# A change to a kernel

A Trainium2 kernel in raw Bass. Each change is traced through the code before it is run; then its result is given, and at the end why.

## The inputs

The reference program's inputs, by name, type and shape:

~~~text
x: float32 [2, 512, 128]
itok_B_6_14: int32 [2]
condB_theta: float32 [2]
condB_phi: float32 [2]
L0_cond_ln_g: float32 [128]
L0_cond_ln_b: float32 [128]
L0_cond_subj_emb: float32 [32, 64]
L0_cond_hyp_w1: float32 [64, 128]
L0_cond_hyp_b1: float32 [128]
L0_cond_hyp_w2: float32 [128, 128]
L0_cond_hyp_b2: float32 [128]
L0_cond_sty_w1: float32 [128, 64]
L0_cond_sty_b1: float32 [64]
L0_cond_sty_w2: float32 [64, 256]
L0_cond_sty_b2: float32 [256]
L0_cond_router_w: float32 [128, 8]
L0_cond_exp_w1: float32 [8, 128, 512]
L0_cond_exp_b1: float32 [8, 512]
L0_cond_exp_w2: float32 [8, 512, 128]
L0_cond_exp_b2: float32 [8, 128]
~~~

## The kernel

This version passes the check below.

~~~python
import math
from contextlib import ExitStack
import concourse.bass as bass
from concourse import mybir
ALU = mybir.AluOpType
ACT = mybir.ActivationFunctionType
AX_X = mybir.AxisListType.X
F32 = mybir.dt.float32
F32R = mybir.dt.float32r
I32 = mybir.dt.int32
P = 128
B = 2
T = 512
TT = T // P
E = 8
FF = 512
DT = 3
FC = FF // P
S = 32
SE = 64
SH = 128
UE = B * FC
UP = 2 * UE
GP = 2 * B
PAIRS = E // 2
GROUPS = E * B
LEAD = 3
NZ = 4
NO = 4
NR = 2
NT = 4
SPLIT_AT = 4
WARM_UP = 7
LOGITS_AT = 6
ROUTE_AT = 4
EXP_AT = ROUTE_AT + 1
COMBINE_T_AT = 12
SINES_AT = 0
FIRST_WEIGHED = {15: 0, 16: 1, 18: 2, 20: 3}
ACT_HIGHS = (5, 7, 9, 11)
POOL_LOWS = (2, 4, 6, 8)
DVE_FROM = 6
WEIGH_AT = 2
LN_EPS = 1e-5
TIME_EPS = 1e-8
GAMMA_EPS = 1e-8
ROUND = 1.5 * 2.0 ** 23
PI_BELOW = 3.1415925
TWO_PI_HIGH = 6.28125
TWO_PI_LOW = 2 * math.pi - TWO_PI_HIGH
PACK = {}
for _name, _rows, _cols in (
        ("subj_emb", S, SE), ("hyp_w1", SE, SH), ("hyp_b1", SH, 1), ("hyp_b2", SH, 1), ("ln_g", P, 1), ("ln_b", P, 1),
        ("sty_b1", SH // 2, 1), ("sty_b2", P, 2), ("router_w", P, E), ("exp_b1", P, E * FC), ("exp_b2", P, E),
        ("hyp_w2", SH, SH), ("sty_w1", SH, SH // 2), ("sty_w2", SH // 2, 2 * P)):
    _start = max((s + c for _, s, c in PACK.values()), default=0)
    PACK[_name] = (_rows, _start, _cols)
PACK_FIRST = PACK["hyp_w2"][1]
PACK_COLS = max(s + c for _, s, c in PACK.values())
def unit_parts(k, first):
    if first:
        return k // FC % 2, k // UE, k % FC
    return k // UE, k // FC % B, k % FC
def highs_by_act(i, k, first):
    return UP // 2 * i + k // 2 + 1 + (sum(u <= k for u in ACT_HIGHS) if first else len(ACT_HIGHS))
def highs_by_dve(i, k, first):
    return UP // 2 * i + (k + 1) // 2 - (sum(u <= k for u in ACT_HIGHS) if first else len(ACT_HIGHS))
def lows_by_dve(i, k, first):
    return UP * i + k + 1 - (sum(u <= k for u in POOL_LOWS) if first else len(POOL_LOWS))
def conditioned_experts_kernel(nc, x_tokens, x_features, subject_ids, theta, phi, params, exp_w, out):
    ctx = ExitStack()
    with ctx:
        def sb(name, shape, dtype=F32):
            return ctx.enter_context(nc.sbuf_tensor(name, shape, dtype))
        def sem(name):
            return ctx.enter_context(nc.semaphore(name))
        x_tok = sb("x_tok", [P, B * TT, P])
        xn_tok = sb("xn_tok", [P, B * TT, P])
        w_raw = sb("w_raw", [P, E, 2 * FF])
        w_hi = [sb(f"w_hi{i}", [P, 2 * FF], F32R) for i in range(2)]
        w_lo = [sb(f"w_lo{i}", [P, 2 * FF], F32R) for i in range(2)]
        b1_now = [sb(f"b1_now{i}", [P, FC]) for i in range(2)]
        h_all = sb("h_all", [P, B, T])
        h_hi = sb("h_hi", [P, B, T], F32R)
        h_lo = sb("h_lo", [P, B, T], F32R)
        hid = [sb(f"hid{i}", [P, T]) for i in range(NR)]
        hid_hi = [sb(f"hid_hi{i}", [P, T], F32R) for i in range(NZ)]
        hid_lo = [sb(f"hid_lo{i}", [P, T], F32R) for i in range(NZ)]
        weighted = [sb(f"weighted{i}", [P, T]) for i in range(NT)]
        y_sum = sb("y_sum", [P, B, T])
        combine_all = sb("combine_all", [P, E, B * T])
        out_tok = sb("out_tok", [P, B, T])
        packed = sb("packed", [P, PACK_COLS])
        def param(name):
            rows, start, cols = PACK[name]
            return packed[0:rows, start:start + cols]
        b1_cols = param("exp_b1")
        b2_cols = param("exp_b2")
        ln_g, ln_b = param("ln_g"), param("ln_b")
        ids = sb("ids", [S, B], I32)
        ids_f = sb("ids_f", [S, B])
        onehot = sb("onehot", [S, B])
        emb_t = sb("emb_t", [SE, B])
        hyp_1 = sb("hyp_1", [SH, B])
        hyp_2 = sb("hyp_2", [SH, B])
        sty_1 = sb("sty_1", [SH // 2, B])
        gamma = sb("gamma", [P, B])
        beta = sb("beta", [P, B])
        soft = sb("soft", [P, 4 * B])
        stats = sb("stats", [P, B * TT, 6])
        mean_var = sb("mean_var", [P, B * TT, 2])
        tok_s = sb("tok_s", [P, B, 8, TT])
        VAR, LN, SEED, SQUARE, HALF_VAR, SQUARE_VAR, RSTD, SHIFT = range(8)
        t_stats = sb("t_stats", [P, B, 6])
        t_mv = sb("t_mv", [P, B, 2])
        t_s = sb("t_s", [P, B, 12])
        SCALE, BIAS, MEAN, WIDTH, OFFSET = 7, 8, 9, 10, 11
        g_squared = sb("g_squared", [P, 2])
        eps = sb("eps", [P, 2])
        part = sb("part", [P, 2], I32)
        part_f = sb("part_f", [P, 4])
        part_odd = sb("part_odd", [P, 1], I32)
        rank_i = sb("rank_i", [P, B * TT, E], I32)
        rank = sb("rank", [P, B * TT, E])
        ident = sb("ident", [P, P])
        above = sb("above", [P, P])
        below = sb("below", [P, P])
        angles = sb("angles", [P, 2, B])
        ang = sb("ang", [P, 12, B])
        rot = sb("rot", [P, B, P])
        rot_t = sb("rot_t", [P, 3, P])
        r3 = [P, B * TT, E]
        shifted = sb("shifted", r3)
        e_prob = sb("e_prob", r3)
        prob = sb("prob", r3)
        pick = sb("pick", r3)
        mask1 = sb("mask1", r3)
        rest = sb("rest", r3)
        mask2 = sb("mask2", r3)
        gates = sb("gates", r3)
        combine = sb("combine", [P, E, B * TT])
        red = sb("red", [P, 10, B * TT])
        combine_t = sb("combine_t", [E * B * TT, P])
        combine_dram = nc.dram_tensor("combine_dram", (E, B * T), F32, kind="Internal").ap()
        z_ps = [ctx.enter_context(nc.psum_tensor(f"z_ps{i}", [P, T], F32)) for i in range(NZ)]
        o_ps = [ctx.enter_context(nc.psum_tensor(f"o_ps{i}", [P, T], F32)) for i in range(NO)]
        xn_t = [o_ps[0], o_ps[1]]
        small_ps = z_ps[2]
        logits_ps = o_ps[2]
        combine_ps = o_ps[3]
        final_ps = [[o_ps[0], o_ps[1]], [z_ps[0], z_ps[1]]]
        eps_ready = sem("eps_ready")
        x_loaded = [sem(f"x_loaded{b}") for b in range(B)]
        subject_loaded = sem("subject_loaded")
        params_loaded = sem("params_loaded")
        params2_loaded = sem("params2_loaded")
        y_init = sem("y_init")
        angles_loaded = sem("angles_loaded")
        w_first_loaded = sem("w_first_loaded")
        w_second_loaded = sem("w_second_loaded")
        w_rest_loaded = sem("w_rest_loaded")
        combine_stored = sem("combine_stored")
        cb_loaded = [sem(f"cb_loaded{q}") for q in range(GP)]
        cb_second_pair_loaded = sem("cb_second_pair_loaded")
        cb_rest_loaded = sem("cb_rest_loaded")
        out_stored = sem("out_stored")
        consts_ready = sem("consts_ready")
        onehot_step = sem("onehot_step")
        subject_mm = sem("subject_mm")
        subject_act = sem("subject_act")
        soft_step = sem("soft_step")
        style_ready = sem("style_ready")
        tok_mean_var = sem("tok_mean_var")
        g_ready = sem("g_ready")
        tok_seed = sem("tok_seed")
        tok_rstd = sem("tok_rstd")
        xn_by_dve = sem("xn_by_dve")
        xn_by_act = sem("xn_by_act")
        xn_t_ready = sem("xn_t_ready")
        t_mean_var = sem("t_mean_var")
        t_seed = sem("t_seed")
        affine_ready = sem("affine_ready")
        h_ready = sem("h_ready")
        h_hi_ready = sem("h_hi_ready")
        h_lo_ready = sem("h_lo_ready")
        logits_ready = sem("logits_ready")
        shifted_ready = sem("shifted_ready")
        e_prob_ready = sem("e_prob_ready")
        rank_ready = sem("rank_ready")
        combine_ready = sem("combine_ready")
        combine_t_ps = sem("combine_t_ps")
        combine_t_ready = sem("combine_t_ready")
        angles_ready = sem("angles_ready")
        sines_ready = sem("sines_ready")
        masks_ready = sem("masks_ready")
        pool_step = sem("pool_step")
        rot_ready = sem("rot_ready")
        dve_step = sem("dve_step")
        w_hi_ready = sem("w_hi_ready")
        w_hi_by_pool = sem("w_hi_by_pool")
        w_lo_ready = sem("w_lo_ready")
        z_ready = sem("z_ready")
        hid_ready = sem("hid_ready")
        hi_by_act = sem("hi_by_act")
        hi_by_dve = sem("hi_by_dve")
        lo_by_dve = sem("lo_by_dve")
        lo_by_pool = sem("lo_by_pool")
        unit_done = sem("unit_done")
        weighted_ready = sem("weighted_ready")
        y_added = sem("y_added")
        final_ready = sem("final_ready")
        out_by_act = sem("out_by_act")
        out_by_dve = sem("out_by_dve")
        b1_copied = sem("b1_copied")
        block = ctx.enter_context(nc.Block())
        HALF = T // 2
        @block.sync
        def _(sp):
            def load_x(b):
                sp.dma_start(x_tok[:, b * TT:(b + 1) * TT, :], x_tokens[:, b]).then_inc(x_loaded[b], 16)
            def load_w(e, loaded):
                sp.dma_start(w_raw[:, e, :], exp_w[e]).then_inc(loaded, 16)
            load_x(0)
            sp.dma_start(ids[:, :], subject_ids.rearrange("(o b) -> o b", o=1).to_broadcast([S, B]))\
                .then_inc(subject_loaded, 16)
            sp.dma_start(packed[:, 0:PACK_FIRST], params[:, 0:PACK_FIRST]).then_inc(params_loaded, 16)
            load_x(1)
            sp.dma_start(packed[:, PACK_FIRST:], params[:, PACK_FIRST:]).then_inc(params2_loaded, 16)
            load_w(0, w_first_loaded)
            load_w(1, w_second_loaded)
            sp.dma_start(y_sum[:, :, :], x_features).then_inc(y_init, 16)
            for e in range(2, E):
                load_w(e, w_rest_loaded)
            sp.wait_ge(combine_t_ready, 1)
            sp.dma_start(combine_dram.rearrange("e (j p) -> (e j) p", p=P), combine_t[:, :]).then_inc(combine_stored, 16)
            sp.wait_ge(combine_stored, 16)
            def load_combine(e, tokens, loaded):
                sp.dma_start(combine_all[:, e, tokens],
                             combine_dram[e:e + 1, tokens].to_broadcast([P, tokens.stop - tokens.start]))\
                    .then_inc(loaded, 16)
            load_combine(0, slice(0, T), cb_loaded[0])
            load_combine(1, slice(0, T), cb_loaded[1])
            load_combine(0, slice(T, B * T), cb_loaded[2])
            load_combine(1, slice(T, B * T), cb_loaded[3])
            for e in range(2, E):
                load_combine(e, slice(0, B * T), cb_second_pair_loaded if e < 4 else cb_rest_loaded)
            for b in range(B):
                sp.wait_ge(out_by_act, b + 1)
                sp.dma_start(out[:, b, 0:HALF], out_tok[:, b, 0:HALF]).then_inc(out_stored, 16)
            sp.wait_ge(out_stored, 2 * B * 16)
        @block.gpsimd
        def _(pool):
            nc.gpsimd.iota(part[:, 0:1], [[0, 1]], base=0, channel_multiplier=1).then_inc(consts_ready, 1)
            nc.gpsimd.memset(ident[:, :], 0.0).then_inc(consts_ready, 1)
            pool.wait_ge(consts_ready, 2)
            nc.gpsimd.affine_select(out=ident[:, :], in_=ident[:, :], compare_op=ALU.not_equal, fill=1.0,
                                    base=0, pattern=[[-1, P]], channel_multiplier=1).then_inc(consts_ready, 1)
            nc.gpsimd.tensor_copy(part_f[:, 0:1], part[:, 0:1]).then_inc(consts_ready, 1)
            nc.gpsimd.memset(eps[:, 0:1], LN_EPS).then_inc(eps_ready, 1)
            nc.gpsimd.memset(eps[:, 1:2], TIME_EPS).then_inc(eps_ready, 1)
            pool.wait_ge(subject_loaded, 16)
            nc.gpsimd.tensor_scalar(ids_f[:, :], ids[:, :], float(S - 1), 0.0, ALU.min, ALU.max)\
                .then_inc(onehot_step, 1)
            pool.wait_ge(onehot_step, 1)
            pool.wait_ge(consts_ready, 4)
            nc.gpsimd.tensor_scalar(onehot[:, :], ids_f[:, :], part_f[0:S, 0:1], None, ALU.is_equal)\
                .then_inc(onehot_step, 1)
            for n, a in enumerate((theta, phi)):
                pool.dma_start(angles[:, n, :], a.rearrange("(o b) -> o b", o=1).to_broadcast([P, B]))\
                    .then_inc(angles_loaded, 16)
            nc.gpsimd.iota(rank_i[:, :, :], [[0, B * TT], [-1, E]], base=E, channel_multiplier=0)\
                .then_inc(consts_ready, 1)
            pool.wait_ge(consts_ready, 5)
            nc.gpsimd.tensor_copy(rank[:, :, :], rank_i[:, :, :]).then_inc(rank_ready, 1)
            for m in (above, below):
                nc.gpsimd.memset(m[:, :], 0.0).then_inc(consts_ready, 1)
            for n, (m, base) in enumerate(((above, 1), (below, -1))):
                pool.wait_ge(consts_ready, 6 + n)
                nc.gpsimd.affine_select(out=m[:, :], in_=m[:, :], compare_op=ALU.not_equal, fill=1.0,
                                        base=base, pattern=[[-1, P]], channel_multiplier=1)\
                    .then_inc(consts_ready, 1)
            def split_low(i, k, half):
                cols = slice(half * FF, (half + 1) * FF)
                if not isinstance(i, int) or i > 0 or k == 2:
                    pool.wait_ge(w_hi_ready, 4 * i + 2 * k + half - 1)
                elif k == 0:
                    pool.wait_ge(w_hi_ready, half + 1)
                else:
                    pool.wait_ge(w_hi_by_pool, half + 1)
                nc.gpsimd.tensor_tensor(w_lo[k % 2][:, cols], w_raw[:, 2 * i + k, cols],
                                        w_hi[k % 2][:, cols].bitcast(F32), ALU.subtract)\
                    .then_inc(w_lo_ready, 1)
            done = [0]
            def settle(ins):
                done[0] += 1
                ins.then_inc(pool_step, 1)
                pool.wait_ge(pool_step, done[0])
            def sine_arguments():
                tt, ts = nc.gpsimd.tensor_tensor, nc.gpsimd.tensor_scalar
                pool.wait_ge(angles_loaded, 32)
                pool.wait_ge(masks_ready, 2)
                settle(ts(ang[:, 0, :], angles[:, 0, :], part_f[:, 2:3], None, ALU.mult))
                settle(ts(ang[:, 1, :], angles[:, 1, :], part_f[:, 1:2], None, ALU.mult))
                settle(tt(ang[:, 2, :], ang[:, 0, :], ang[:, 1, :], ALU.add))
                settle(ts(ang[:, 3, :], ang[:, 2, :], 1 / (2 * math.pi), ROUND, ALU.mult, ALU.add))
                settle(ts(ang[:, 4, :], ang[:, 3, :], -ROUND, None, ALU.add))
                settle(ts(ang[:, 5, :], ang[:, 4, :], -TWO_PI_HIGH, None, ALU.mult))
                settle(tt(ang[:, 6, :], ang[:, 2, :], ang[:, 5, :], ALU.add))
                settle(ts(ang[:, 5, :], ang[:, 4, :], -TWO_PI_LOW, None, ALU.mult))
                settle(tt(ang[:, 7, :], ang[:, 6, :], ang[:, 5, :], ALU.add))
                settle(ts(ang[:, 8, :], ang[:, 7, :], PI_BELOW, -PI_BELOW, ALU.min, ALU.max))
                settle(ts(ang[:, 7, :], ang[:, 8, :], 0.0, 2.0, ALU.max, ALU.mult))
                settle(tt(ang[:, 6, :], ang[:, 7, :], ang[:, 8, :], ALU.subtract))
                ts(ang[:, 9, :], ang[:, 6, :], -1.0, math.pi / 2, ALU.mult, ALU.add).then_inc(angles_ready, 1)
            def rotation(b):
                tt, ts = nc.gpsimd.tensor_tensor, nc.gpsimd.tensor_scalar
                pool.wait_ge(sines_ready, 2)
                settle(ts(ang[:, 0, :], ang[:, 10, :], part_f[:, 3:4], None, ALU.mult))
                settle(tt(ang[:, 1, :], ang[:, 0, :], ang[:, 10, :], ALU.subtract))
                for n, (m, c) in enumerate(((ident, 11), (below, 0), (above, 1))):
                    settle(ts(rot_t[:, n, :], m[:, :], ang[:, c, b:b + 1], None, ALU.mult))
                settle(tt(rot_t[:, 0, :], rot_t[:, 0, :], rot_t[:, 1, :], ALU.add))
                tt(rot[:, b, :], rot_t[:, 0, :], rot_t[:, 2, :], ALU.add).then_inc(rot_ready, 1)
                pool.wait_ge(rot_ready, b + 1)
            def add_group(i, q, first=False):
                pool.wait_ge(weighted_ready, GP * i + q + 1)
                b = q // 2 if first else q % B
                if first and q % 2 == 0:
                    pool.wait_ge(y_init, 16)
                elif first:
                    pool.wait_ge(y_added, q)
                else:
                    pool.wait_ge(y_added, GP * i + q - B + 1)
                nc.gpsimd.tensor_tensor(y_sum[:, b, :], y_sum[:, b, :], weighted[q % NT][:, :], ALU.add)\
                    .then_inc(y_added, 1)
            def copy_high(half):
                cols = slice(half * FF, (half + 1) * FF)
                nc.gpsimd.tensor_copy(w_hi[1][:, cols], w_raw[:, 1, cols]).then_inc(w_hi_by_pool, 1)
            split_low(0, 0, 0)
            pool.wait_ge(w_second_loaded, 16)
            copy_high(0)
            split_low(0, 0, 1)
            split_low(0, 1, 0)
            copy_high(1)
            split_low(0, 1, 1)
            for k in POOL_LOWS:
                pool.wait_ge(hid_ready, k + 1)
                if k >= NZ:
                    pool.wait_ge(unit_done, k - NZ + 1)
                nc.gpsimd.tensor_tensor(hid_lo[k % NZ][:, :], hid[k % NR][:, :],
                                        hid_hi[k % NZ][:, :].bitcast(F32), ALU.subtract).then_inc(lo_by_pool, 1)
            split_low(0, 2, 0)
            sine_arguments()
            split_low(0, 2, 1)
            for q in range(GP - 1):
                add_group(0, q, first=True)
            pool.wait_ge(y_added, GP - 1)
            with pool.Fori(1, PAIRS - 1) as i:
                split_low(i, 1, 0)
                add_group(i, -1)
                split_low(i, 1, 1)
                add_group(i, 0)
                add_group(i, 1)
                split_low(i, 2, 0)
                split_low(i, 2, 1)
                add_group(i, 2)
            rotation(0)
            split_low(PAIRS - 1, 1, 0)
            add_group(PAIRS - 1, -1)
            split_low(PAIRS - 1, 1, 1)
            rotation(1)
            for q in range(GP - 1):
                add_group(PAIRS - 1, q)
        @block.scalar
        def _(act):
            nc.scalar.preload_act_table_set("natural_log_exp_and_others")
            act.wait_ge(eps_ready, 2)
            def seed(b):
                act.wait_ge(tok_mean_var, TT * (b + 1))
                nc.scalar.activation(tok_s[:, b, LN, :], mean_var[:, b * TT:(b + 1) * TT, 1], ACT.Ln,
                                     bias=eps[:, 0:1]).then_inc(tok_seed, 1)
                act.wait_ge(tok_seed, 2 * b + 1)
                nc.scalar.activation(tok_s[:, b, SEED, :], tok_s[:, b, LN, :], ACT.Exp, scale=-0.5)\
                    .then_inc(tok_seed, 1)
            def normalise_rest(b):
                act.wait_ge(tok_rstd, 2 * (b + 1))
                for t in range(DT, TT):
                    nc.scalar.activation(xn_tok[:, b * TT + t, :], x_tok[:, b * TT + t, :], ACT.Identity,
                                         scale=tok_s[:, b, RSTD, t:t + 1], bias=tok_s[:, b, SHIFT, t:t + 1])\
                        .then_inc(xn_by_act, 1)
            def time_ln(b):
                act.wait_ge(t_mean_var, b + 1)
                nc.scalar.activation(t_s[:, b, LN:LN + 1], t_mv[:, b, 1:2], ACT.Ln, scale=g_squared[:, 0:1],
                                     bias=eps[:, 1:2]).then_inc(t_seed, 1)
            def time_exp(b):
                act.wait_ge(t_seed, 2 * b + 1)
                nc.scalar.activation(t_s[:, b, SEED:SEED + 1], t_s[:, b, LN:LN + 1], ACT.Exp, scale=-0.5)\
                    .then_inc(t_seed, 1)
            def h_high(b):
                act.wait_ge(affine_ready, 2 * (b + 1))
                nc.scalar.activation(h_hi[:, b, :], xn_t[b][:, :], ACT.Identity,
                                     scale=t_s[:, b, SCALE:SCALE + 1], bias=t_s[:, b, BIAS:BIAS + 1])\
                    .then_inc(h_hi_ready, 1)
            def h_float(b):
                act.wait_ge(affine_ready, 2 * (b + 1))
                nc.scalar.activation(h_all[:, b, :], xn_t[b][:, :], ACT.Identity,
                                     scale=t_s[:, b, SCALE:SCALE + 1], bias=t_s[:, b, BIAS:BIAS + 1])\
                    .then_inc(h_ready, 1)
            def split_high(i, k, half):
                cols = slice(half * FF, (half + 1) * FF)
                nc.scalar.activation(w_hi[k % 2][:, cols], w_raw[:, 2 * i + k, cols], ACT.Copy)\
                    .then_inc(w_hi_ready, 1)
            act.wait_ge(subject_mm, 1)
            nc.scalar.copy(emb_t[:, :], small_ps[0:SE, 0:B]).then_inc(subject_act, 1)
            seed(0)
            act.wait_ge(subject_mm, 2)
            nc.scalar.activation(hyp_1[:, :], small_ps[:, 2:2 + B], ACT.Relu, bias=param("hyp_b1"))\
                .then_inc(subject_act, 1)
            normalise_rest(0)
            act.wait_ge(subject_mm, 3)
            nc.scalar.activation(hyp_2[:, :], small_ps[:, 4:4 + B], ACT.Identity, bias=param("hyp_b2"))\
                .then_inc(subject_act, 1)
            act.wait_ge(subject_mm, 4)
            nc.scalar.activation(sty_1[:, :], small_ps[0:SH // 2, 6:6 + B], ACT.Relu, bias=param("sty_b1"))\
                .then_inc(subject_act, 1)
            seed(1)
            act.wait_ge(w_first_loaded, 16)
            split_high(0, 0, 0)
            act.wait_ge(subject_mm, 5)
            graw, braw = small_ps[:, 8:8 + B], small_ps[:, 10:10 + B]
            gamma_b, beta_b = param("sty_b2")[:, 0:1], param("sty_b2")[:, 1:2]
            nc.scalar.activation(soft[:, 0:B], graw, ACT.Abs, bias=gamma_b).then_inc(soft_step, 1)
            nc.scalar.activation(soft[:, 3 * B:4 * B], graw, ACT.Relu, bias=gamma_b).then_inc(soft_step, 1)
            act.wait_ge(soft_step, 1)
            nc.scalar.activation(soft[:, B:2 * B], soft[:, 0:B], ACT.Exp, scale=-1.0).then_inc(soft_step, 1)
            act.wait_ge(g_ready, 1)
            time_ln(0)
            act.wait_ge(soft_step, 3)
            nc.scalar.activation(soft[:, 2 * B:3 * B], soft[:, B:2 * B], ACT.Ln, bias=1.0).then_inc(soft_step, 1)
            time_exp(0)
            nc.scalar.activation(beta[:, :], braw, ACT.Identity, bias=beta_b).then_inc(soft_step, 1)
            def copy_b1(i, k):
                nc.scalar.copy(b1_now[k % 2][:, :], b1_cols[:, bass.ds((2 * i + k) * FC, FC)])\
                    .then_inc(b1_copied, 1)
            def hidden(i, k, first):
                u = UP * i + k
                parity, _, c = unit_parts(k, first)
                bias = b1_now[parity][:, c:c + 1]
                act.wait_ge(z_ready, u + 1)
                if k % 2 == 0 or first and k in ACT_HIGHS:
                    if not (first and k < NZ):
                        act.wait_ge(unit_done, u - NZ + 1)
                    nc.scalar.activation(hid_hi[k % NZ][:, :], z_ps[k % NZ][:, :], ACT.Relu, bias=bias)\
                        .then_inc(hi_by_act, 1)
                if first and k - NR in POOL_LOWS:
                    act.wait_ge(lo_by_pool, POOL_LOWS.index(k - NR) + 1)
                elif not first or k >= NR:
                    act.wait_ge(lo_by_dve, lows_by_dve(i, k - NR, first))
                nc.scalar.activation(hid[k % NR][:, :], z_ps[k % NZ][:, :], ACT.Relu, bias=bias)\
                    .then_inc(hid_ready, 1)
            split_high(0, 0, 1)
            h_high(0)
            h_float(0)
            normalise_rest(1)
            copy_b1(0, 0)
            copy_b1(0, 1)
            def exponentials():
                act.wait_ge(shifted_ready, 1)
                nc.scalar.activation(e_prob[:, :, :], shifted[:, :, :], ACT.Exp).then_inc(e_prob_ready, 1)
            def combine_columns():
                act.wait_ge(combine_t_ps, 1)
                nc.scalar.copy(combine_t[:, :], combine_ps[0:E * B * TT, 0:P]).then_inc(combine_t_ready, 1)
            def sines():
                act.wait_ge(angles_ready, 1)
                nc.scalar.activation(ang[:, 10, :], ang[:, 8, :], ACT.Sin).then_inc(sines_ready, 1)
                nc.scalar.activation(ang[:, 11, :], ang[:, 9, :], ACT.Sin).then_inc(sines_ready, 1)
            def first_split(k):
                if k == UP - FC:
                    act.wait_ge(w_rest_loaded, (E - 2) * 16)
                    act.wait_ge(hid_ready, UP - FC)
                    copy_b1(0, 2)
                    split_high(0, 2, 0)
                if k == UP - 1:
                    act.wait_ge(unit_done, UP - FC)
                    split_high(0, 2, 1)
            def pair(i, last=False):
                for k in range(UP):
                    if k % UE == 0:
                        act.wait_ge(b1_copied, 2 * i + k // UE + 1)
                    hidden(i, k, first=False)
                    if last and k == SINES_AT:
                        sines()
                    half = k % UE - SPLIT_AT
                    if half in (0, 1) and not (last and k >= UE):
                        if half == 0:
                            copy_b1(i, k // UE + 1)
                        split_high(i, k // UE + 1, half)
            def time_seed():
                time_ln(1)
                time_exp(1)
            first_extra = {1: time_seed, 3: lambda: h_float(1), 4: lambda: h_high(1), EXP_AT: exponentials,
                           COMBINE_T_AT: combine_columns}
            for k in range(UP):
                if k in (0, FC):
                    act.wait_ge(b1_copied, k // FC + 1)
                hidden(0, k, first=True)
                if k in first_extra:
                    first_extra[k]()
                first_split(k)
            with act.Fori(1, PAIRS - 1) as i:
                pair(i)
            pair(PAIRS - 1, last=True)
            for b in range(B):
                act.wait_ge(final_ready, 2 * b + 1)
                nc.scalar.copy(out_tok[:, b, 0:HALF], final_ps[b][0][:, 0:HALF]).then_inc(out_by_act, 1)
            for b in range(B):
                act.wait_ge(out_by_dve, b + 1)
                act.dma_start(out[:, b, HALF:T], out_tok[:, b, HALF:T]).then_inc(out_stored, 16)
        @block.vector
        def _(dve):
            done = [0]
            def step(ins):
                done[0] += 1
                ins.then_inc(dve_step, 1)
                return done[0]
            def settle(ins):
                dve.wait_ge(dve_step, step(ins))
            def token_stats(b, tiles):
                dve.wait_ge(x_loaded[b], 16)
                for t in tiles:
                    n = step(nc.vector.bn_stats(stats[:, b * TT + t, :], x_tok[:, b * TT + t, :]))
                return n - len(tiles)
            def token_variances(b, n):
                s = tok_s[:, b]
                for t in range(TT):
                    dve.wait_ge(dve_step, n + 1 + t)
                    nc.vector.bn_aggr(mean_var[:, b * TT + t, :], stats[:, b * TT + t, :]).then_inc(tok_mean_var, 1)
                dve.wait_ge(tok_mean_var, TT * (b + 1))
                step(nc.vector.tensor_scalar(s[:, HALF_VAR, :], mean_var[:, b * TT:(b + 1) * TT, 1], -0.5,
                                             -LN_EPS / 2, ALU.mult, ALU.add))
            def token_rstd(b):
                s = tok_s[:, b]
                dve.wait_ge(tok_seed, 2 * (b + 1))
                settle(nc.vector.tensor_tensor(s[:, SQUARE, :], s[:, SEED, :], s[:, SEED, :], ALU.mult))
                settle(nc.vector.tensor_tensor(s[:, SQUARE_VAR, :], s[:, SQUARE, :], s[:, HALF_VAR, :], ALU.mult))
                nc.vector.scalar_tensor_tensor(s[:, RSTD, :], s[:, SQUARE_VAR, :], 1.5, s[:, SEED, :],
                                               ALU.add, ALU.mult).then_inc(tok_rstd, 1)
                dve.wait_ge(tok_rstd, 2 * b + 1)
                nc.vector.scalar_tensor_tensor(s[:, SHIFT, :], mean_var[:, b * TT:(b + 1) * TT, 0], -1.0,
                                               s[:, RSTD, :], ALU.mult, ALU.mult).then_inc(tok_rstd, 1)
            def normalise(b):
                for t in range(DT):
                    nc.vector.tensor_scalar(xn_tok[:, b * TT + t, :], x_tok[:, b * TT + t, :],
                                            mean_var[:, b * TT + t, 0:1], tok_s[:, b, RSTD, t:t + 1],
                                            ALU.subtract, ALU.mult).then_inc(xn_by_dve, 1)
            def time_stats(b):
                s = t_s[:, b]
                dve.wait_ge(xn_t_ready, b + 1)
                settle(nc.vector.bn_stats(t_stats[:, b, :], xn_t[b][:, :]))
                nc.vector.bn_aggr(t_mv[:, b, :], t_stats[:, b, :]).then_inc(t_mean_var, 1)
                dve.wait_ge(t_mean_var, b + 1)
                step(nc.vector.tensor_scalar(s[:, HALF_VAR:HALF_VAR + 1], t_mv[:, b, 1:2], g_squared[:, 1:2],
                                             -TIME_EPS / 2, ALU.mult, ALU.add))
                settle(nc.vector.tensor_scalar(s[:, SQUARE:SQUARE + 1], t_mv[:, b, 0:1], ln_g, ln_b,
                                               ALU.mult, ALU.add))
                settle(nc.vector.tensor_scalar(s[:, MEAN:MEAN + 1], s[:, SQUARE:SQUARE + 1], ln_b, -1.0,
                                               ALU.subtract, ALU.mult))
            def affine(b):
                s = t_s[:, b]
                def col(n):
                    return s[:, n:n + 1]
                dve.wait_ge(t_seed, 2 * (b + 1))
                n = step(nc.vector.tensor_scalar(col(SQUARE_VAR), col(SEED), col(SEED), col(HALF_VAR),
                                                 ALU.mult, ALU.mult))
                dve.wait_ge(dve_step, n - 1)
                step(nc.vector.tensor_scalar(col(WIDTH), gamma[:, b:b + 1], ln_g, None, ALU.mult))
                step(nc.vector.tensor_scalar(col(OFFSET), gamma[:, b:b + 1], col(MEAN), None, ALU.mult))
                dve.wait_ge(dve_step, n)
                settle(nc.vector.tensor_scalar(col(RSTD), col(SQUARE_VAR), 1.5, col(SEED), ALU.add, ALU.mult))
                nc.vector.tensor_scalar(col(SCALE), col(RSTD), col(WIDTH), None, ALU.mult).then_inc(affine_ready, 1)
                dve.wait_ge(soft_step, 5)
                nc.vector.tensor_scalar(col(BIAS), col(RSTD), col(OFFSET), beta[:, b:b + 1], ALU.mult, ALU.add)\
                    .then_inc(affine_ready, 1)
            def feature_masks():
                dve.wait_ge(consts_ready, 4)
                step(nc.vector.tensor_scalar(part[:, 1:2], part[:, 0:1], 2, None, ALU.bitwise_and))
                n = step(nc.vector.tensor_scalar(part_odd[:, :], part[:, 0:1], 1, None, ALU.bitwise_and))
                dve.wait_ge(dve_step, n)
                n = step(nc.vector.tensor_scalar(part_f[:, 1:2], part[:, 1:2], 0.5, None, ALU.mult))
                nc.vector.tensor_copy(part_f[:, 3:4], part_odd[:, :]).then_inc(masks_ready, 1)
                dve.wait_ge(dve_step, n)
                nc.vector.tensor_scalar(part_f[:, 2:3], part_f[:, 1:2], -1.0, 1.0, ALU.mult, ALU.add)\
                    .then_inc(masks_ready, 1)
            def split_h(b):
                dve.wait_ge(h_ready, b + 1)
                dve.wait_ge(h_hi_ready, b + 1)
                nc.vector.tensor_tensor(h_lo[:, b, :], h_all[:, b, :], h_hi[:, b, :].bitcast(F32), ALU.subtract)\
                    .then_inc(h_lo_ready, 1)
            n = token_stats(0, range(TT))
            token_variances(0, n)
            token_stats(1, range(2))
            token_rstd(0)
            normalise(0)
            n = token_stats(1, range(2, TT))
            token_variances(1, n - 2)
            dve.wait_ge(params_loaded, 16)
            settle(nc.vector.tensor_tensor(g_squared[:, 0:1], ln_g, ln_g, ALU.mult))
            nc.vector.tensor_scalar(g_squared[:, 1:2], g_squared[:, 0:1], -0.5, None, ALU.mult).then_inc(g_ready, 1)
            dve.wait_ge(g_ready, 1)
            time_stats(0)
            dve.wait_ge(soft_step, 4)
            step(nc.vector.scalar_tensor_tensor(gamma[:, :], soft[:, 2 * B:3 * B], GAMMA_EPS,
                                                  soft[:, 3 * B:4 * B], ALU.add, ALU.add))
            affine(0)
            token_rstd(1)
            normalise(1)
            split_h(0)
            time_stats(1)
            def over(m):
                return red[:, m, :].unsqueeze(2).to_broadcast([P, B * TT, E])
            def reduce(m, src, op):
                settle(nc.vector.tensor_reduce(red[:, m, :], src[:, :, :], axis=AX_X, op=op))
            def tt(o, a, b_, op):
                settle(nc.vector.tensor_tensor(o[:, :, :], a[:, :, :], b_, op))
            def largest(m, src):
                reduce(m, src, ALU.max)
                tt(pick, src, over(m), ALU.is_equal)
                tt(pick, pick, rank[:, :, :], ALU.mult)
            def first_of(m, mask):
                reduce(m, pick, ALU.max)
                tt(mask, rank, over(m), ALU.is_equal)
            def route_1():
                dve.wait_ge(logits_ready, B)
                logits = logits_ps[:, 0:B * TT * E].rearrange("p (j e) -> p j e", e=E)
                settle(nc.vector.tensor_reduce(red[:, 0, :], logits, axis=AX_X, op=ALU.max))
                nc.vector.tensor_tensor(shifted[:, :, :], logits, over(0), ALU.subtract).then_inc(shifted_ready, 1)
            def route_2():
                dve.wait_ge(e_prob_ready, 1)
                reduce(1, e_prob, ALU.add)
                settle(nc.vector.reciprocal(red[:, 2, :], red[:, 1, :]))
                tt(prob, e_prob, over(2), ALU.mult)
            def route_3():
                dve.wait_ge(rank_ready, 1)
                largest(3, prob)
            def route_4():
                first_of(4, mask1)
                settle(nc.vector.scalar_tensor_tensor(rest[:, :, :], mask1[:, :, :], -2.0, prob[:, :, :],
                                                      ALU.mult, ALU.add))
            def route_5():
                largest(5, rest)
            def route_6():
                first_of(6, mask2)
                tt(mask1, mask1, mask2[:, :, :], ALU.add)
                tt(gates, prob, mask1[:, :, :], ALU.mult)
                reduce(7, gates, ALU.add)
                settle(nc.vector.reciprocal(red[:, 8, :], red[:, 7, :]))
                nc.vector.tensor_tensor(combine[:, :, :].rearrange("p e j -> p j e"), gates[:, :, :], over(8),
                                        ALU.mult).then_inc(combine_ready, 1)
            routing = dict(enumerate((route_1, route_2, route_3, route_4, route_5, route_6), ROUTE_AT))
            def split_unit(i, k, first):
                dve.wait_ge(hid_ready, UP * i + k + 1)
                if not (first and k < NZ):
                    dve.wait_ge(unit_done, UP * i + k - NZ + 1)
                if k % 2 == 1 and not (first and k in ACT_HIGHS):
                    nc.vector.tensor_copy(hid_hi[k % NZ][:, :], hid[k % NR][:, :]).then_inc(hi_by_dve, 1)
                    dve.wait_ge(hi_by_dve, highs_by_dve(i, k, first))
                nc.vector.tensor_tensor(hid_lo[k % NZ][:, :], hid[k % NR][:, :],
                                        hid_hi[k % NZ][:, :].bitcast(F32), ALU.subtract).then_inc(lo_by_dve, 1)
            def weigh_group(i, q, first=False):
                b, e = (q // 2, q % 2) if first else (q % B, 2 * i + q // B)
                dve.wait_ge(unit_done, UP * i + (q + 1) * FC)
                if not (first and q < NT):
                    dve.wait_ge(y_added, GP * i + q - NT + 1)
                nc.vector.scalar_tensor_tensor(weighted[q % NT][:, :], o_ps[q % NO][:, :],
                                               b2_cols[:, bass.ds(e, 1)],
                                               combine_all[:, e, b * T:(b + 1) * T], ALU.add, ALU.mult)\
                    .then_inc(weighted_ready, 1)
            for k in range(UP + DVE_FROM):
                if k not in POOL_LOWS:
                    split_unit(0, k, first=True)
                if k == 1:
                    affine(1)
                if k in routing:
                    routing[k]()
                if k == FC:
                    split_h(1)
                if k == UP - FC:
                    feature_masks()
                if k in FIRST_WEIGHED:
                    dve.wait_ge(cb_loaded[FIRST_WEIGHED[k]], 16)
                    weigh_group(0, FIRST_WEIGHED[k], first=True)
            dve.wait_ge(cb_second_pair_loaded, 2 * 16)
            with dve.Fori(1, PAIRS - 1) as i:
                for k in range(DVE_FROM, UP + DVE_FROM):
                    split_unit(i, k, first=False)
                    if k % FC == WEIGH_AT:
                        weigh_group(i, k // FC - 1)
                    if k == UP:
                        dve.wait_ge(cb_rest_loaded, (E - 4) * 16)
            for k in range(DVE_FROM, UP):
                split_unit(PAIRS - 1, k, first=False)
                if k % FC == WEIGH_AT:
                    weigh_group(PAIRS - 1, k // FC - 1)
            dve.wait_ge(unit_done, E * UE)
            for half in range(2):
                cols = slice(half * HALF, (half + 1) * HALF)
                nc.vector.scalar_tensor_tensor(weighted[-1][:, cols], o_ps[-1][:, cols], b2_cols[:, E - 1:E],
                                               combine_all[:, E - 1, (B - 1) * T + half * HALF:(B - 1) * T + (half + 1) * HALF],
                                               ALU.add, ALU.mult).then_inc(weighted_ready, 1)
            for b in range(B):
                dve.wait_ge(final_ready, 2 * b + 2)
                nc.vector.tensor_copy(out_tok[:, b, HALF:T], final_ps[b][1][:, 0:HALF]).then_inc(out_by_dve, 1)
        @block.tensor
        def _(pe):
            def mm(o, l, r, start=True, stop=True):
                return nc.tensor.matmul(o, l, r, start=start, stop=stop)
            def transposed(o, i, n=P):
                return nc.tensor.transpose(o, i, ident[0:n, 0:n])
            def keep_warm(n, cols=P):
                for _ in range(n):
                    mm(z_ps[3][:, 0:cols], ident[:, :], ident[:, 0:cols])
            def transpose_tokens(b, tiles=range(TT)):
                for t in tiles:
                    if t < DT:
                        pe.wait_ge(xn_by_dve, b * DT + t + 1)
                    else:
                        pe.wait_ge(xn_by_act, b * (TT - DT) + t - DT + 1)
                    m = transposed(xn_t[b][:, t * P:(t + 1) * P], xn_tok[:, b * TT + t, :])
                if t == TT - 1:
                    m.then_inc(xn_t_ready, 1)
            pe.wait_ge(consts_ready, 3)
            pe.wait_ge(onehot_step, 2)
            pe.wait_ge(params_loaded, 16)
            mm(small_ps[0:SE, 0:B], param("subj_emb"), onehot[:, :]).then_inc(subject_mm, 1)
            pe.wait_ge(subject_act, 1)
            mm(small_ps[:, 2:2 + B], param("hyp_w1"), emb_t[:, :]).then_inc(subject_mm, 1)
            pe.wait_ge(params2_loaded, 16)
            pe.wait_ge(subject_act, 2)
            mm(small_ps[:, 4:4 + B], param("hyp_w2"), hyp_1[:, :]).then_inc(subject_mm, 1)
            transpose_tokens(0, [0])
            pe.wait_ge(subject_act, 3)
            mm(small_ps[0:SH // 2, 6:6 + B], param("sty_w1"), hyp_2[:, :]).then_inc(subject_mm, 1)
            transpose_tokens(0, range(1, TT))
            pe.wait_ge(subject_act, 4)
            mm(small_ps[:, 8:8 + B], param("sty_w2")[:, 0:P], sty_1[:, :])
            mm(small_ps[:, 10:10 + B], param("sty_w2")[:, P:2 * P], sty_1[:, :]).then_inc(subject_mm, 1)
            def high_passes(i, k, first=False):
                parity, b, c = unit_parts(k, first)
                if k in ((0, FC) if first else (0, UE)):
                    pe.wait_ge(w_lo_ready, 4 * i + 2 * parity + 1)
                if not (first and k < NZ):
                    pe.wait_ge(hid_ready, UP * i + k - NZ + 1)
                elif k == 2:
                    pe.wait_ge(soft_step, 5)
                if first and k in (0, UE):
                    pe.wait_ge(h_hi_ready, b + 1)
                z = z_ps[k % NZ][:, :]
                cols = slice(c * P, (c + 1) * P)
                mm(z, w_hi[parity][:, cols], h_hi[:, b, :], True, False)
                mm(z, w_lo[parity][:, cols], h_hi[:, b, :], False, False)
            def low_pass(k, first=False):
                parity, b, c = unit_parts(k, first)
                if first and k in (0, UE):
                    pe.wait_ge(h_lo_ready, b + 1)
                mm(z_ps[k % NZ][:, :], w_hi[parity][:, c * P:(c + 1) * P], h_lo[:, b, :], False, True)\
                    .then_inc(z_ready, 1)
            def second_product(i, k, first=False):
                parity, _, c = unit_parts(k % UP, first)
                if k in ((0, FC) if first else (0, UE)):
                    pe.wait_ge(w_lo_ready, 4 * i + 2 * parity + 2)
                if c == 0:
                    if not first:
                        pe.wait_ge(weighted_ready, GP * i + k // FC - NO + 1)
                    elif k < 2 * FC:
                        pe.wait_ge(h_ready, k // FC + 1)
                        pe.wait_ge(h_hi_ready, k // FC + 1)
                    elif k == 2 * FC:
                        pe.wait_ge(shifted_ready, 1)
                    elif k == 3 * FC:
                        pe.wait_ge(combine_t_ready, 1)
                o = o_ps[k // FC % NO][:, :]
                cols = slice(FF + c * P, FF + (c + 1) * P)
                if k % 2 == 0 or first and k in ACT_HIGHS:
                    pe.wait_ge(hi_by_act, highs_by_act(i, k, first))
                else:
                    pe.wait_ge(hi_by_dve, highs_by_dve(i, k, first))
                mm(o, w_hi[parity][:, cols], hid_hi[k % NZ][:, :], c == 0, False)
                mm(o, w_lo[parity][:, cols], hid_hi[k % NZ][:, :], False, False)
                if first and k in POOL_LOWS:
                    pe.wait_ge(lo_by_pool, POOL_LOWS.index(k) + 1)
                else:
                    pe.wait_ge(lo_by_dve, lows_by_dve(i, k, first))
                mm(o, w_hi[parity][:, cols], hid_lo[k % NZ][:, :], False, c == FC - 1).then_inc(unit_done, 1)
            def logits(b):
                if b == 0:
                    pe.wait_ge(params_loaded, 16)
                pe.wait_ge(h_ready, b + 1)
                for j in range(b * TT, (b + 1) * TT):
                    m = mm(logits_ps[:, j * E:(j + 1) * E], h_all[:, b, (j % TT) * P:(j % TT + 1) * P],
                           param("router_w"))
                m.then_inc(logits_ready, 1)
            def combine_transpose():
                pe.wait_ge(combine_ready, 1)
                transposed(combine_ps[0:E * B * TT, 0:P], combine[:, :, :].rearrange("p e j -> p (e j)"))\
                    .then_inc(combine_t_ps, 1)
            keep_warm(WARM_UP)
            high_passes(0, 0, first=True)
            high_passes(0, 1, first=True)
            transpose_tokens(1)
            low_pass(0, first=True)
            low_pass(1, first=True)
            high_passes(0, 2, first=True)
            low_pass(2, first=True)
            for k in range(LEAD, UP):
                if k == LOGITS_AT:
                    logits(1)
                high_passes(0, k, first=True)
                low_pass(k, first=True)
                if k == LEAD:
                    logits(0)
                if k >= LEAD:
                    second_product(0, k - LEAD, first=True)
                if k == COMBINE_T_AT:
                    combine_transpose()
            with pe.Fori(1, PAIRS) as i:
                for k in range(UP):
                    high_passes(i, k)
                    low_pass(k)
                    second_product(i, k - LEAD)
            def final_sum(b, half, stop):
                return mm(final_ps[b][half][:, 0:HALF], rot[:, b, :], y_sum[:, b, half * HALF:(half + 1) * HALF],
                          True, stop)
            for k in range(-LEAD, -1):
                second_product(PAIRS, k)
            pe.wait_ge(hid_ready, E * UE - 2)
            pe.wait_ge(rot_ready, B)
            pe.wait_ge(y_added, GROUPS - 2)
            for half in range(2):
                final_sum(1, half, False)
            second_product(PAIRS, -1)
            pe.wait_ge(y_added, GROUPS - 1)
            for half in range(2):
                final_sum(0, half, True).then_inc(final_ready, 1)
            for half in range(2):
                pe.wait_ge(weighted_ready, GROUPS + half)
                mm(final_ps[1][half][:, 0:HALF], rot[:, 1, :], weighted[-1][:, half * HALF:(half + 1) * HALF],
                   False, True).then_inc(final_ready, 1)
def kernel(**inputs):
    import numpy as np
    import concourse.bacc as bacc
    from concourse.bass_utils import run_bass_kernel_spmd
    own = {k.removeprefix("L0_cond_"): np.asarray(v) for k, v in inputs.items()}
    columns = {
        "subj_emb": own["subj_emb"], "hyp_w1": own["hyp_w1"], "hyp_w2": own["hyp_w2"],
        "sty_w1": own["sty_w1"], "sty_w2": own["sty_w2"], "router_w": own["router_w"],
        "hyp_b1": own["hyp_b1"][:, None], "hyp_b2": own["hyp_b2"][:, None], "sty_b1": own["sty_b1"][:, None],
        "ln_g": own["ln_g"][:, None], "ln_b": own["ln_b"][:, None],
        "sty_b2": own["sty_b2"].reshape(2, P).T,
        "exp_b1": own["exp_b1"].reshape(E * FC, P).T,
        "exp_b2": own["exp_b2"].T,
    }
    params = np.zeros((P, PACK_COLS), own["ln_g"].dtype)
    for name, (rows, start, cols) in PACK.items():
        params[0:rows, start:start + cols] = columns[name]
    w2_rows = own["exp_w2"].reshape(E, FC, P, P).transpose(0, 2, 1, 3).reshape(E, P, FF)
    arrays = {
        "x_tokens": own["x"].reshape(B, TT, P, P).transpose(2, 0, 1, 3),
        "x_features": own["x"].transpose(2, 0, 1),
        "subject_ids": own["itok_B_6_14"],
        "theta": own["condB_theta"],
        "phi": own["condB_phi"],
        "params": params,
        "exp_w": np.concatenate([own["exp_w1"], w2_rows], axis=2),
    }
    arrays = {f"{k}_dram": np.ascontiguousarray(v) for k, v in arrays.items()}
    nc = bacc.Bacc("TRN2", target_bir_lowering=False, num_devices=1)
    args = [nc.dram_tensor(k, v.shape, mybir.dt.from_np(v.dtype), kind="ExternalInput").ap()
            for k, v in arrays.items()]
    out = nc.dram_tensor("out_dram", (P, B, T), F32, kind="ExternalOutput").ap()
    conditioned_experts_kernel(nc, *args, out)
    got = run_bass_kernel_spmd(nc, [arrays], core_ids=[0]).results[0]["out_dram"]
    return np.ascontiguousarray(got.transpose(1, 2, 0))
~~~

## The check

Each version is built for the chip and then run in the instruction-level simulator with its race detector on. The run must end, and the outputs must be finite and agree with the reference within bounds. A version can fail by a data race, a semaphore race, a deadlock, NaN or inf, wrong values, a read of memory that it has not written, or a refusal by the build. The simulator fills memory that was never written with NaN and refuses most reads of bytes that still belong to an earlier tile.

## Change 1, to the kernel above

~~~diff
--- before.py
+++ after.py
@@ -265,6 +265,9 @@
             pool.wait_ge(consts_ready, 4)
             nc.gpsimd.tensor_scalar(onehot[:, :], ids_f[:, :], part_f[0:S, 0:1], None, ALU.is_equal)\
                 .then_inc(onehot_step, 1)
+            for b in range(B):
+                pool.wait_ge(tok_mean_var, TT * (b + 1))
+                nc.gpsimd.tensor_scalar(tok_s[:, b, RSTD, :], mean_var[:, b * TT:(b + 1) * TT, 1], LN_EPS, -0.5, ALU.add, ALU.pow).then_inc(tok_rstd, 1)
             for n, a in enumerate((theta, phi)):
                 pool.dma_start(angles[:, n, :], a.rearrange("(o b) -> o b", o=1).to_broadcast([P, B]))\
                     .then_inc(angles_loaded, 16)
@@ -541,10 +544,6 @@
             def token_rstd(b):
                 s = tok_s[:, b]
                 dve.wait_ge(tok_seed, 2 * (b + 1))
-                settle(nc.vector.tensor_tensor(s[:, SQUARE, :], s[:, SEED, :], s[:, SEED, :], ALU.mult))
-                settle(nc.vector.tensor_tensor(s[:, SQUARE_VAR, :], s[:, SQUARE, :], s[:, HALF_VAR, :], ALU.mult))
-                nc.vector.scalar_tensor_tensor(s[:, RSTD, :], s[:, SQUARE_VAR, :], 1.5, s[:, SEED, :],
-                                               ALU.add, ALU.mult).then_inc(tok_rstd, 1)
                 dve.wait_ge(tok_rstd, 2 * b + 1)
                 nc.vector.scalar_tensor_tensor(s[:, SHIFT, :], mean_var[:, b * TT:(b + 1) * TT, 0], -1.0,
                                                s[:, RSTD, :], ALU.mult, ALU.mult).then_inc(tok_rstd, 1)
~~~

### Trace

1. Hunks in order.
 - Hunk 1 (gpsimd): after the `onehot` instruction, a loop over b = 0, 1 waits `tok_mean_var >= 4(b+1)`. It then computes (`mean_var` column 1 + `LN_EPS`) pow -0.5 into `tok_s[:, b, RSTD, :]` and increments `tok_rstd`. Shapes are [128, 4] on both sides.
 - Hunk 2 (vector): `token_rstd` loses two settled steps and the `RSTD` write with its `tok_rstd` increment. It keeps the `tok_seed` wait, the `tok_rstd >= 2b+1` wait and the `SHIFT` instruction.

2. Is the value the same? Before, the seed s = exp(-0.5 ln(var+eps)) got one Newton step, s(1.5 - 0.5(var+eps)s²). Now (var+eps)^-0.5 is taken directly. `tensor_scalar` applies ALU.add with `LN_EPS`, then ALU.pow with -0.5. Variance is non-negative, so the base is positive. This gives the same quantity within rounding.

3. Are the operands legal? All are fp32 in SBUF and none is in PSUM. The input steps by 2 elements (8 bytes) and the output is contiguous, both over 128 partitions. Each Q7 core handles its own partitions. The Trainium skill does not say whether Pool implements pow, so this stays the residual doubt.

4. Are `mean_var` reads covered? For b = 0, `token_variances(0, n)` increments `tok_mean_var` once per bn_aggr, so 4 means tiles 0..3. For b = 1, 8 means tiles 4..7. Only those instructions increment it, and Pool waits for 4 and 8. Nothing rewrites `mean_var`.

5. Two engines now increment `tok_rstd`. Which values can occur?
 - Pool b=0 brings it to 1; DVE waits for 1.
 - `SHIFT(0)` brings it to 2.
 - Pool b=1 needs `tok_mean_var` 8, whose increments 5..8 come from bn_aggr instructions issued on DVE after `SHIFT(0)`.
 - It then reaches 3, DVE waits for 3, and `SHIFT(1)` brings it to 4.

6. Could Pool's second increment stand in for `SHIFT(0)` at ACT's `act.wait_ge(tok_rstd, 2 * (b + 1))`? That needs bn_aggr 5..8 to complete before `SHIFT(0)`. The PSUM page of the Trainium skill gives VectorE's queue as strict FIFO. Between them `token_variances(1, ...)` also waits on `dve_step` 6..9, and the last two come from bn_stats placed after `SHIFT(0)`. The chain is `SHIFT(0)`, later DVE completions, Pool's wait, Pool's increment. The order of the four increments is fixed, so the wait for 2 means Pool 0 plus `SHIFT(0)`.

7. DVE's `normalise(b)` reads `RSTD` after the wait for 2b+1. For b=1 a count of 3 requires Pool 1, because `SHIFT(1)` is still behind the wait. ACT reads `RSTD` and `SHIFT` after 2 and 4. Both bytes are covered.

8. The removed settles shift `dve_step`. Run by hand:
 - `token_stats(0)` takes 1..4, and `HALF_VAR` takes 5.
 - The first two bn_stats of b=1 take 6, 7; the next two take 8, 9, formerly 10, 11.
 - That call returns 9 - 2 = 7, and `token_variances(1, n - 2)` gets 5, so it waits for 6, 7, 8, 9 for tiles 0..3.
 These match exactly; before, the first two waits were looser than necessary (8, 9). All other uses derive from `done`, so absolute shifts are harmless.

9. Waits lost with the settles: they covered steps 6, 7 for b=0 (now waited in step 8's loop) and, for both b, `SQUARE` and `SQUARE_VAR`, which no longer exist. `affine(0)` settles its own `RSTD` after `WIDTH` and `OFFSET`. `HALF_VAR` and `SEED` of the token stage are now dead writes, with no reader to race.

10. Does the Pool stall close a cycle? Pool at b=1 needs DVE past `token_rstd(0)`, which needs `tok_seed` 2 from ACT. ACT's `seed(0)` follows `subject_mm >= 1`, which needs `onehot_step` 2 and `consts_ready` 3, and ACT's own wait for `eps_ready` 2. All of those are issued on Pool before the loop. DVE then needs `x_loaded[1]`, a DMA with no wait on Pool. `rank_ready`, the masks, the angles and the splits are needed only later. There is no cycle.

11. Later Pool counts: `consts_ready` is 4 before the loop and the rank iota makes 5. `wait_ge(consts_ready, 5)`, then 6 and 7, keep their meaning. Loop variable `b` collides with nothing, since `add_group` and `rotation` have their own.

12. Weighing: no fault follows from the printed lines. The riskiest new access is Pool's `RSTD` write sharing `tok_rstd` with DVE's `SHIFT`, closed by `pool.wait_ge(tok_mean_var, TT * (b + 1))` and DVE's `tok_rstd` wait. The remaining risk is refusal of pow on Pool, or a detector disliking two incrementing engines. The forecast is a pass.

Verdict before the run: it passes the check (chance of passing: 75 in 100).

### Result

The version was refused by the build.

~~~text
AssertionError: tensor_scalar on nc.gpsimd: op0=add and op1=pow must each be one of bypass, add, subtract, mult, max, min, is_equal, is_gt, is_ge, is_le, is_lt, the Pool engine's TENSOR_SCALAR op set (neuron-cc: NCC_IXCG966 "Instruction engine check failed (Pool)"; a bit-vector op pair is a Vector-engine-only form there, NCC_IBIR766). not_equal and the bit-vector ops run on nc.vector.tensor_scalar; divide, pow, mod and abs_max on neither engine's tensor_scalar
  line 879, in kernel: conditioned_experts_kernel(nc, *args, out)
  line 251, in conditioned_experts_kernel: @block.gpsimd
  line 270, in _: nc.gpsimd.tensor_scalar(tok_s[:, b, RSTD, :], mean_var[:, b * TT:(b + 1) * TT, 1], LN_EPS, -0.5, ALU.add, ALU.pow).then_inc(tok_rstd, 1)
~~~

## Trying a fix

The build refuses the `nc.gpsimd.tensor_scalar` at line 270 because its `op1=pow` is outside Pool's listed set; `op0=add` is inside it. Step 3 left this as a doubt. The added line that writes `tok_s[:, b, RSTD, :]` set it off. The message rules out `pow` on `nc.vector.tensor_scalar` too, so changing engine does not help. A repair has to form the root on Pool without `pow` in a `tensor_scalar`; `add` and `mult` are in the listed set. ACT still writes the seed, exp(-0.5 ln(var+eps)), so Pool can take the former Newton step after `tok_seed` reaches 2(b+1). Its factor `HALF_VAR` has no other reader, and computing it on Pool from `mean_var` avoids a wait on `dve_step`. The dependent Pool steps need `settle`, so its definition moves up. No other printed Pool instruction uses `pow`.

~~~diff
--- before.py
+++ after.py
@@ -266,7 +266,19 @@
             nc.gpsimd.tensor_scalar(onehot[:, :], ids_f[:, :], part_f[0:S, 0:1], None, ALU.is_equal)\
                 .then_inc(onehot_step, 1)
+            done = [0]
+            def settle(ins):
+                done[0] += 1
+                ins.then_inc(pool_step, 1)
+                pool.wait_ge(pool_step, done[0])
             for b in range(B):
+                s = tok_s[:, b]
                 pool.wait_ge(tok_mean_var, TT * (b + 1))
-                nc.gpsimd.tensor_scalar(tok_s[:, b, RSTD, :], mean_var[:, b * TT:(b + 1) * TT, 1], LN_EPS, -0.5, ALU.add, ALU.pow).then_inc(tok_rstd, 1)
+                settle(nc.gpsimd.tensor_scalar(s[:, HALF_VAR, :], mean_var[:, b * TT:(b + 1) * TT, 1], -0.5,
+                                               -LN_EPS / 2, ALU.mult, ALU.add))
+                pool.wait_ge(tok_seed, 2 * (b + 1))
+                settle(nc.gpsimd.tensor_tensor(s[:, SQUARE, :], s[:, SEED, :], s[:, SEED, :], ALU.mult))
+                settle(nc.gpsimd.tensor_tensor(s[:, SQUARE_VAR, :], s[:, SQUARE, :], s[:, HALF_VAR, :], ALU.mult))
+                settle(nc.gpsimd.tensor_scalar(s[:, SQUARE, :], s[:, SQUARE_VAR, :], 1.5, None, ALU.add))
+                nc.gpsimd.tensor_tensor(s[:, RSTD, :], s[:, SQUARE, :], s[:, SEED, :], ALU.mult).then_inc(tok_rstd, 1)
             for n, a in enumerate((theta, phi)):
                 pool.dma_start(angles[:, n, :], a.rearrange("(o b) -> o b", o=1).to_broadcast([P, B]))\
@@ -294,9 +306,4 @@
                                         w_hi[k % 2][:, cols].bitcast(F32), ALU.subtract)\
                     .then_inc(w_lo_ready, 1)
-            done = [0]
-            def settle(ins):
-                done[0] += 1
-                ins.then_inc(pool_step, 1)
-                pool.wait_ge(pool_step, done[0])
             def sine_arguments():
                 tt, ts = nc.gpsimd.tensor_tensor, nc.gpsimd.tensor_scalar
@@ -540,6 +547,4 @@
                     nc.vector.bn_aggr(mean_var[:, b * TT + t, :], stats[:, b * TT + t, :]).then_inc(tok_mean_var, 1)
                 dve.wait_ge(tok_mean_var, TT * (b + 1))
-                step(nc.vector.tensor_scalar(s[:, HALF_VAR, :], mean_var[:, b * TT:(b + 1) * TT, 1], -0.5,
-                                             -LN_EPS / 2, ALU.mult, ALU.add))
             def token_rstd(b):
                 s = tok_s[:, b]
~~~

Every Pool op is now in the listed set, and each dependent step is settled. `pool_step` simply runs on into `sine_arguments`. Without `HALF_VAR`, DVE's bn_stats take counts 1..4 and 5..8, and `token_variances(1, n - 2)` waits for 5..8. The new risk is a cycle through `tok_seed` 4: `seed(1)` needs `subject_mm` 4 and `tok_rstd` 2, neither of which needs Pool beyond its first `RSTD`. A pass is likely. Chance of passing: 90 in 100.

The patched version passed the check.

The run confirms that the build accepts the three hunks together and that their order and values hold; none was tested alone, and nothing ran on a chip. The patch cures the fault but gives up the direct power, and Pool waits for `tok_seed`. "has to form the root on Pool" is too strong: putting the former multiplies and adds back on DVE would also meet the rule, though it would undo the change. "Every Pool op" is too wide: the list binds `tensor_scalar`, while `affine_select` still takes `ALU.not_equal`. DVE's `tok_seed` wait could go too.

## Why change 1 failed

The rule comes from the build's message: both ops of a Pool `tensor_scalar` must belong to that instruction's own set, and the builder tests this as it traces the block, before any order or value counts. Before the change these lines were protected by their form: ACT made the seed with `ACT.Ln` and `ACT.Exp`, and DVE refined it by multiplies and adds.

On a chip. The build refuses this version, so no program exists and nothing reaches a chip.

The trace in hindsight. Step 3 went wrong. It checked dtype, memory, strides and partitions, but left the power on Pool as a "residual doubt", and step 12 carried that doubt into a pass. It was treated as a mild risk instead of being weighed against the code.

In the kernel before the change, every Pool `tensor_scalar` uses only mult, add, min, max or is_equal, and no instruction on any engine uses pow. That made pow on Pool the one untried operation and the first thing to weigh, though those lines hint at the rule and do not prove it.

Step 8 has a wording fault. The old waits were 8, 9, 10, 11 against bn_stats at 6, 7, 10, 11, so the first two were stricter than needed, not looser. The new values 6 to 9 are right for the failing version; the patched version also drops DVE's `HALF_VAR` step, so there they become 5 to 8. The semaphore and cycle arguments of steps 4 to 7 and 10 hold on the printed code; the failing version was not run.

To carry over. When a change brings an ALU op that the kernel has not used to `nc.gpsimd.tensor_scalar`, check op0 and op1 each against Pool's op set for that instruction before tracing semaphores; pow is refused there, whatever the operands.
